# A change to a kernel

A Trainium2 kernel in raw Bass. Each change is traced through the code before it is run; then its result is given, and at the end why.

## The inputs

From the reference program:

~~~python
kernel_name = 'mk_prb_d1_jaxref_r8_b42707'
_drawn_inputs = setup_inputs
def setup_inputs(seed: int=0):
    np.random.seed(seed)
    _w = jnp.asarray
    def _L0_attn_setup():
        import jax, jax.numpy as jnp
        import numpy as np
        B, T, D, R = (4, 256, 128, 32)
        key = jax.random.key(seed)
        kx, ku = jax.random.split(key)
        x = jax.random.normal(kx, (B, T, D), dtype=jnp.float32)
        U = jax.random.normal(ku, (D, R), dtype=jnp.float32) * 0.05
        return {'x': x, 'U': U}
    _L0_attn_in = _L0_attn_setup()
    def _L0_ffn_setup():
        import jax, jax.numpy as jnp
        import numpy as np
        B, S, H = (4, 256, 128)
        E, K = (8, 2)
        I_R, I_S = (4 * H, 8 * H)
        CAP_FACTOR = 1.25
        SCALE = 1.0
        key = jax.random.key(seed)
        ks = jax.random.split(key, 9)
        std = 0.02
        return {'x': jax.random.normal(ks[0], (B, S, H), jnp.float32), 'router_w': std * jax.random.normal(ks[1], (E, H), jnp.float32), 'rg': std * jax.random.normal(ks[2], (E, H, I_R), jnp.float32), 'ru': std * jax.random.normal(ks[3], (E, H, I_R), jnp.float32), 'rd': std * jax.random.normal(ks[4], (E, I_R, H), jnp.float32), 'sg': std * jax.random.normal(ks[5], (H, I_S), jnp.float32), 'su': std * jax.random.normal(ks[6], (H, I_S), jnp.float32), 'sd': std * jax.random.normal(ks[7], (I_S, H), jnp.float32)}
    _L0_ffn_in = _L0_ffn_setup()
    _d = {'L0_attn_x': _L0_attn_in['x'], 'L0_attn_U': _L0_attn_in['U'], 'L0_ffn_router_w': _L0_ffn_in['router_w'], 'L0_ffn_rg': _L0_ffn_in['rg'], 'L0_ffn_ru': _L0_ffn_in['ru'], 'L0_ffn_rd': _L0_ffn_in['rd'], 'L0_ffn_sg': _L0_ffn_in['sg'], 'L0_ffn_su': _L0_ffn_in['su'], 'L0_ffn_sd': _L0_ffn_in['sd']}
    _x0 = _d['L0_attn_x']
    _d['L0_attn_x'] = jax.random.normal(jax.random.fold_in(jax.random.key(seed), 1), (4, 512, 128), dtype=_x0.dtype)
    del _x0
    return _d
def setup_inputs(seed=0):
    import zlib
    import numpy as np
    out = dict(_drawn_inputs(seed))
    spreads = {}
    factors = {'L0_attn_U': 8.0,
     'L0_ffn_router_w': 8.0,
     'L0_ffn_rg': 8.0,
     'L0_ffn_ru': 8.0,
     'L0_ffn_rd': 8.0,
     'L0_ffn_sg': 6.802,
     'L0_ffn_su': 6.762,
     'L0_ffn_sd': 6.765}
    for name, (base, spread) in spreads.items():
        noise = np.random.default_rng([zlib.crc32(name.encode()), seed]).standard_normal(out[name].shape)
        drawn = base * np.exp(spread * noise) if base else spread * noise
        out[name] = jnp.asarray(drawn.astype(out[name].dtype))
    for name, factor in factors.items():
        out[name] = (out[name] * factor).astype(out[name].dtype)
    return out
~~~

## The kernel

This version passes the check below. Parts that the changes do not touch are left out, as marked.

~~~python
from contextlib import ExitStack
import concourse.bass as bass
from concourse import mybir
ALU = mybir.AluOpType
ACT = mybir.ActivationFunctionType
AX_X = mybir.AxisListType.X
F32 = mybir.dt.float32
F32R = mybir.dt.float32r
BF16 = mybir.dt.bfloat16
I32 = mybir.dt.int32
P = 128
LN_EPS = 1e-5
RMS_EPS = 1.1920928955078125e-07
CAP_FACTOR = 1.25
TOP_K = 2
def moe_attention_kernel(nc, x_in, U_in, rw_in, rg_in, ru_in, rd_in, sg_in, su_in, sd_in, out):
    B, S, D = x_in.shape
    R = U_in.shape[1]
    E, _, IR = rg_in.shape
    IS = sg_in.shape[1]
    assert D == P and S == 512 and R == 32 and TOP_K == 2
    T = B * S
    NT = T // P
    TG = S // P
    CAP = max(int(CAP_FACTOR * T / E), 1)
    CR = IR // P
    CS = IS // P
# ... lines 28 to 30 left out
    PASSES = [(0,), (1, 2, 3)]
    pass_of = [i for i, gs in enumerate(PASSES) for _ in gs]
    assert len(pass_of) == B
    WARMING = 60
# ... lines 35 to 42 stand in the diff
    JOBS = [("block", 1), ("expert", 0), ("block", 2)] + [("expert", e) for e in range(1, E)] + [("block", B - 1)]
    ORDER = [(*job, c) for job in [("block", 0)] + JOBS for c in range(CS if job[0] == "block" else CR)]
    LAST = len(ORDER) - 1
# ... lines 46 to 59 left out
    def closing_chunk(job):
        kind, i = job
        return at[kind, i, (CS if kind == "block" else CR) - 1]
# ... lines 63 to 78 left out
    with ExitStack() as ctx:
        def sb(name, shape, dt=F32):
            return ctx.enter_context(nc.sbuf_tensor(name, shape, dt))
        def sem(name):
            return ctx.enter_context(nc.semaphore(name))
# ... lines 84 to 86 left out
        xn = row1[:, :, 2:RW]
        xn_ones = row1[:, :, 2:RW + 1]
        xnT_hi = sb("xnT_hi", [P, T], F32R)
        xnT_lo = sb("xnT_lo", [P, T], F32R)
        ident = sb("ident", [P, P])
# ... lines 92 to 111 left out
        assert CAP % (2 * R) == 0 and (E - 1) * CAP < 256 * 2 * R
# ... lines 113 to 115 left out
        U_raw = sb("U_raw", [P, R])
        UW_hi = sb("UW_hi", [P, 3 * R + E], F32R)
        UW_lo = sb("UW_lo", [P, 3 * R + E], F32R)
        U_hi, U_lo = [t[:, 0:3 * R].rearrange("p (j r) -> p j r", j=3) for t in (UW_hi, UW_lo)]
        rw_hi, rw_lo = [t[:, 3 * R:3 * R + E] for t in (UW_hi, UW_lo)]
        yL = sb("yL", [P, T], F32R)
        yR = sb("yR", [P, T], F32R)
        rden = sb("rden", [P, NT])
        stats = sb("stats", [P, NT, 6])
# ... lines 125 to 134 stand in the diff
        z = sb("z", [P, NT, E])
        z2 = sb("z2", [P, NT, E])
        key = sb("key", [P, NT, E])
# ... lines 138 to 154 left out
        sw_raw = sb("sw_raw", [P, 2, IS])
        sw_hi = sb("sw_hi", [P, 2, IS], F32R)
        sw_lo = sb("sw_lo", [P, 2, IS], F32R)
# ... lines 158 to 191 left out
        with ExitStack() as room:
            probs = room.enter_context(nc.sbuf_tensor("probs", [P, 2, TG, S], F32))
            ysq = room.enter_context(nc.sbuf_tensor("ysq", [P, S], F32))
            norm_parts = room.enter_context(nc.sbuf_tensor("norm_parts", [P, S], F32R))
            lgT = room.enter_context(nc.sbuf_tensor("lgT", [P, S], F32))
# ... lines 197 to 201 left out
        bank = [ctx.enter_context(nc.psum_tensor(f"bank{i}", [P, 512], F32)) for i in range(8)]
        gate_b = [bank[0], bank[2]]
        up_ring = [bank[1], bank[3], bank[4]]
        down_b = [bank[4], bank[5]]
        sums_b = bank[5]
        turn_b = [bank[6], bank[7]]
        end_score_b = [bank[7], bank[6], bank[0], bank[4]]
        end_att_b = [bank[2], bank[1], bank[3], bank[7]]
        end_turn_b = bank[6]
        def score_bank(b, j):
# ... lines 212 to 218 stand in the diff
        first_down_b = down_b[1]
        LR = slice(3 * R, 3 * R + E)
        FIRST_BANKS = [(0, 1), (2, 3), (4, 5), (6, 7), (1, 2), (1, 2), (3, 0), (1, 2)]
# ... lines 222 to 225 left out
        def y_source(g):
            return y_kept if g == 2 else y_b[g]
        def gate_bank(q):
            return bank[FIRST_BANKS[q][0]] if q < FIRST else gate_b[(q - FIRST) % 2]
        def up_bank(q):
            return bank[FIRST_BANKS[q][1]] if q < FIRST else up_ring[(q - FIRST) % 3]
        rw_ps = bank[7][:, 2 * P:2 * P + E]
        assert 4 * E == P // B
        lg_ps = bank[0][:, :].rearrange("p (j g i) -> p j g i", j=TG, g=B)[:, :, :, 0:E]
        rank_cols = slice(NT * 2 * E, NT * 3 * E)
        rank_ps = bank[0][:, rank_cols].rearrange("p (e t) -> p e t", e=E)
        tot_ps = bank[0][:, NT * 3 * E:NT * 4 * E]
# ... lines 238 to 240 left out
        sw_loaded = [sem(f"sw_loaded{h}") for h in range(CS // 2)]
# ... lines 242 to 252 left out
        out_written = sem("out_written")
        pool_step = sem("pool_step")
        ids_set, ident_set, consts = sem("ids_set"), sem("ident_set"), sem("consts")
# ... lines 256 to 263 stand in the diff
        lgT_zeroed = sem("lgT_zeroed")
        rw_turned, rw_hi_s, rw_ready = sem("rw_turned"), sem("rw_hi_s"), sem("rw_ready")
        U_hi_s, U_ready = sem("U_hi_s"), sem("U_ready")
        xnT_turned, xnT_hi_s, xnT_ready = sem("xnT_turned"), sem("xnT_hi_s"), sem("xnT_ready")
# ... lines 268 to 271 left out
        y_done, y_hi_s, y_ready = sem("y_done"), sem("y_hi_s"), sem("y_ready")
# ... lines 273 to 276 left out
        m2_ready, e2_asked, e2_ready = sem("m2_ready"), sem("e2_asked"), sem("e2_ready")
        sel_ready, rank_done = sem("sel_ready"), sem("rank_done")
        pos_ready = sem("pos_ready")
# ... lines 280 to 286 stand in the diff
        gate_done, chunk_done = sem("gate_done"), sem("chunk_done")
        silu_ready, hid_ready = sem("silu_ready"), sem("hid_ready")
        first_down, turned = sem("first_down"), sem("turned")
# ... lines 290 to 306 left out
        def _(sp):
            def load_expert_weights(e, s):
                sp.dma_start(ew_raw[:, s, 0, :], rg_in[e]).then_inc(ew_loaded[s], 16)
                sp.dma_start(ew_raw[:, s, 1, :], ru_in[e]).then_inc(ew_loaded[s], 16)
# ... lines 311 to 313 left out
            def load_slots(e):
# ... lines 315 to 318 left out
                sp.dma_start(xg[0:TAIL, e % XB, 2, :], rows[2 * P:CAP, :]).then_inc(xg_loaded[s], 16)
            def load_x(g):
                sp.dma_start(acc[:, TG * g:TG * g + TG, :], x_v[g]).then_inc(x_in_s[g], 16)
            def load_shared(h, first, last):
                cols = slice(2 * P * first, 2 * P * last)
                sp.dma_start(sw_raw[:, 0, cols], sg_in[:, cols]).then_inc(sw_loaded[h], 16)
                sp.dma_start(sw_raw[:, 1, cols], su_in[:, cols]).then_inc(sw_loaded[h], 16)
            sp.dma_start(acc[:, 0:2, :], x_v[0][:, 0:2, :]).then_inc(x_in_s[0], 16)
# ... lines 327 to 330 left out
            sp.dma_start(U_raw[:, :], U_in).then_inc(U_loaded, 16)
            load_shared(2, 2, 3)
            load_shared(3, 3, 4)
            sp.wait_ge(fill_set, 1)
            sp.wait_ge(fill_zeroed, 1)
            sp.dma_start(slots_dram.rearrange("(p a) d -> p a d", p=P),
                         fill[:, :].rearrange("p (o d) -> p o d", o=1).to_broadcast([P, E * CAP // P, RW])
                         ).then_inc(slots_emptied, 16)
            sp.dma_start(sd[:, :, :], sd_in.rearrange("(c p) d -> p c d", p=P)).then_inc(sd_loaded, 16)
            sp.wait_ge(xn_ready, B)
# ... lines 341 to 348 stand in the diff
            sp.dma_start(routed_dram.rearrange("(p a) d -> p a d", p=P),
                         fill[:, 2:RW].rearrange("p (o d) -> p o d", o=1).to_broadcast([P, 2 * T // P, D])
                         ).then_inc(routed_zeroed, 16)
            def next_expert_weights(e):
                wait_expert_weights(sp, e - 2)
                load_expert_weights(e, e % 2)
            def next_down(e):
                wait_expert_down_weights(sp, e - 2)
                load_down(e, e % 2)
            def next_slots(e):
                before = e - XB
                sp.wait_ge(eo_written[before % 2], 48 * (before // 2 + 1))
                load_slots(e)
            def load_routed(k):
                for g in range(B):
                    sp.dma_start(routed[:, k, TG * g:TG * g + TG, :].rearrange("p t d -> p (t d)"), routed_v[k, g]
                                 ).then_inc(routed_loaded[k][g], 16)
            for e in range(2, 5):
                next_expert_weights(e)
                next_down(e)
                if e == 2:
                    sp.wait_ge(scattered[0], 16 * NT)
                    sp.wait_ge(xg_padded, 1)
                    load_slots(0)
            sp.wait_ge(scattered[1], 16 * NT)
# ... lines 374 to 385 left out
            for i in range(2):
                sp.wait_ge(eo_written[i], 48 * ((E - i) // 2))
            load_routed(0)
            sp.wait_ge(eo_written[1], 48 * (E // 2))
            load_routed(1)
            for g in range(B - 1):
                sp.wait_ge(summed, B + g + 1)
                sp.dma_start(out_v[g], acc[:, TG * g:TG * g + TG, :]).then_inc(out_written, 16)
            for h in range(2):
                sp.wait_ge(att_added, 2 * (B - 1) + 2 * (h + 1))
                sp.dma_start(out_v[B - 1][:, 2 * h:2 * h + 2, :],
                             acc[:, TG * (B - 1) + 2 * h:TG * (B - 1) + 2 * h + 2, :]).then_inc(out_written, 16)
            sp.wait_ge(out_written, 16 * (B + 1))
        @block.gpsimd
        def _(pool):
# ... lines 401 to 420 left out
            los = ident[:, NR].rearrange("p (i k) -> p i k", k=4)
            after(G.tensor_tensor(lo_rows[:, :], los[:, :, 1], los[:, :, 2], ALU.add))
            after(G.tensor_tensor(lo_pairs[:, :], lo_rows[:, 0:2], lo_rows[:, 2:4], ALU.add))
            after(G.tensor_tensor(minus_lo[:, :], lo_pairs[:, 0:1], lo_pairs[:, 1:2], ALU.add))
            G.tensor_scalar(minus_lo[:, :], minus_lo[:, :], -1.0, None, ALU.mult)
# ... lines 426 to 433 left out
            def split_shared(i):
                cols = slice(2 * P * i, 2 * P * (i + 1))
                pool.wait_ge(sw_hi_s, i + 1)
                G.tensor_tensor(sw_lo[:, :, cols], sw_raw[:, :, cols], sw_hi[:, :, cols].bitcast(F32),
                                ALU.subtract).then_inc(sw_ready, 1)
            def normalize(g):
                t = TG * g + ON_DVE[g]
# ... lines 441 to 455 stand in the diff
            G.tensor_tensor(rms[:, :], std[:, :], rstd[:, 1, :], ALU.mult).then_inc(rms_ready, 1)
            split_shared(3)
            def route_places():
                G.tensor_copy(row1[:, :, 1].bitcast(I32), place_i[:, 0, :])
                after(G.tensor_copy(row2[:, :, 1].bitcast(I32), place_i[:, 1, :]))
            def route_gap():
                pool.wait_ge(m2_ready, 1)
                after(G.tensor_tensor(gap[:, :], m2[:, :], m1[:, :], ALU.subtract))
                G.tensor_scalar(gap[:, :], gap[:, :], -87.5, None, ALU.max).then_inc(e2_asked, 1)
            def route_weights():
                pool.wait_ge(e2_ready, 1)
                G.tensor_scalar(top_w[:, :], th[:, :], -0.5, 0.5, ALU.mult, ALU.add)
                after(G.tensor_tensor(shares[:, :, :], swaps[:, 0:2, :],
                                      e2[:, :].rearrange("p (o t) -> p o t", o=1).to_broadcast([P, 2, NT]), ALU.mult))
                after(G.tensor_tensor(shares[:, :, :], shares[:, :, :], swaps[:, 1:3, :], ALU.add))
                G.tensor_tensor(row1[:, :, 0], top_w[:, :], shares[:, 0, :], ALU.mult)
                after(G.tensor_tensor(row2[:, :, 0], top_w[:, :], shares[:, 1, :], ALU.mult))
            def route_in_order():
                pool.wait_ge(second_ready, 1)
                after(G.tensor_tensor(behind[:, :], i1, i2, ALU.subtract))
                after(G.tensor_scalar(behind[:, :], behind[:, :], 0.0, None, ALU.max))
                G.tensor_tensor(in_order[:, 0, :], i1, behind[:, :], ALU.subtract)
                G.tensor_tensor(in_order[:, 1, :], i2, behind[:, :], ALU.add).then_inc(order_ready, 1)
# ... lines 479 to 491 left out
            pool.wait_ge(xn_ready, B)
            pool.wait_ge(xn_ready_act, B)
# ... lines 494 to 501 left out
            def split_weights(e):
                pool.wait_ge(ew_hi_s, 2 * (e + 1))
                hi, lo = weights_of(e)
                G.tensor_tensor(lo, ew_raw[:, e % 2, :, :], hi.bitcast(F32), ALU.subtract).then_inc(ew_split_pool, 1)
            def split_down_weights(e):
                pool.wait_ge(rd_hi_s, e + 1)
                hi, lo = down_weights_of(e)
                G.tensor_tensor(lo, rd_raw[:, e % 2, :, :], hi.bitcast(F32), ALU.subtract).then_inc(rd_split_pool, 1)
# ... lines 510 to 524 left out
                if e + RD < E:
                    split_down_weights(e + RD)
        @block.scalar
        def _(act):
# ... lines 529 to 536 stand in the diff
                    last = C.activation(xn[:, t, :], acc[:, t, :], ACT.Identity, bias=nmr[:, t:t + 1],
# ... lines 538 to 545 stand in the diff
                C.copy(yR[0:3 * R, cols], y_source(g)[0:3 * R, :]).then_inc(y_hi_s, 1)
            def keep_y():
                act.wait_ge(y_done, 3)
                C.copy(y_kept[0:3 * R, :], y_b[2][0:3 * R, :]).then_inc(y_kept_s, 1)
            def square_y(g):
                own, copy = slice(R * g, R * g + R), slice(R * min(g, 2), R * min(g, 2) + R)
                if g == 2:
                    act.wait_ge(y_kept_s, 1)
                else:
                    act.wait_ge(y_done, g + 1)
                C.activation(ysq[own, :], y_source(g)[copy, :], ACT.Square).then_inc(ysq_ready, 1)
            def copy_logits(g):
                act.wait_ge(y_done, g + 1)
                C.copy(lgT[R * g:R * g + E, :], y_b[g][LR, :]).then_inc(lgT_copied, 1)
            def n_hi():
                act.wait_ge(n_done, 1)
                C.copy(norm_parts[NR, :], norm_b[NR, :]).then_inc(nhi_ready, 1)
            def n_left(g):
                act.wait_ge(norm_split, 1)
                C.activation(yL[NR, S * g:S * g + S], norm_parts[NR, :].bitcast(F32), ACT.Identity,
                             bias=first_two[g][NR, :], scale=last_two[g][NR, :]).then_inc(yL_ready, 1)
            def first_n_right():
                C.activation(yR[NR, 0:S], norm_parts[NR, :].bitcast(F32), ACT.Identity,
                             bias=last_two[0][NR, :], scale=first_two[0][NR, :]).then_inc(first_yR, 1)
# ... lines 570 to 579 left out
            def silu_chunk(q):
                act.wait_ge(gate_done, q + 1)
# ... lines 582 to 584 left out
                C.activation(silu[:, q % 2, 0:n], gate_bank(q)[:, 0:n], ACT.Silu).then_inc(silu_ready, 1)
            def split_hi(q):
# ... lines 587 to 590 left out
                C.copy(hid_hi[:, w % PARTS, 0:n], up_bank(q)[:, 0:n]).then_inc(hid_hi_s, 1)
            def copy_out(job):
# ... lines 593 to 595 left out
                C.copy(turned_out[:, 0:width(q)], sums_b[:, 0:width(q)]).then_inc(out_copied, 1)
            def round_weights(e, w):
                if w == 0:
                    act.wait_ge(ew_loaded[e % 2], 32 * (e // 2 + 1))
                    if e >= EW:
                        act.wait_ge(chunk_done, at["expert", e - EW, CR - 1] + 1)
                    elif e >= 3:
                        act.wait_ge(att_done, 2 * (B - 1))
                C.copy(weights_of(e)[0][:, w, :], ew_raw[:, e % 2, w, :]).then_inc(ew_hi_s, 1)
            def round_down_weights(e):
                act.wait_ge(rd_loaded[e % 2], 16 * (e // 2 + 1))
                if e == 1:
                    act.wait_ge(chunk_done, CS)
# ... lines 609 to 613 left out
                C.copy(down_weights_of(e)[0], rd_raw[:, e % 2, :, :]).then_inc(rd_hi_s, 1)
            def slots_hi(e):
                act.wait_ge(xg_turned, e + 1)
                if e >= 2:
                    act.wait_ge(chunk_done, at["expert", e - 2, CR - 1] + 1)
                C.copy(xgT_hi[:, e % 2, :], turn_b[0][:, 0:CAP]).then_inc(xg_hi_s, 1)
            def round_shared(i):
                cols = slice(2 * P * i, 2 * P * (i + 1))
                act.wait_ge(sw_loaded[i], 32)
# ... lines 623 to 638 stand in the diff
            silu_chunk(0)
            normalize(1)
            silu_chunk(1)
            normalize(2)
            turned_hi(1)
            silu_chunk(2)
            normalize(3)
            silu_chunk(3)
            turned_hi(2)
            silu_chunk(4)
            turned_hi(3)
            round_shared(3)
# ... lines 651 to 667 left out
            C.activation(th[:, :], gap[:, :], ACT.Tanh, scale=0.5).then_inc(e2_ready, 1)
# ... lines 669 to 681 left out
            C.copy(sd_hi, sd[:, :, :]).then_inc(sd_hi_s, 1)
# ... lines 683 to 724 left out
        def _(dve):
            steps = [0]
            V = nc.vector
            def mark(ins):
                steps[0] += 1
                ins.then_inc(dve_step, 1)
            def settle():
                dve.wait_ge(dve_step, steps[0])
# ... lines 733 to 738 stand in the diff
            for g in range(B):
                V.memset(half[R * g:R * g + R, 4 * g:4 * g + 4], -0.5)
                if g > 0:
                    V.memset(half[R * g:R * g + R, 0:4 * g], 0.0)
                if g < B - 1:
                    V.memset(half[R * g:R * g + R, 4 * g + 4:4 * B], 0.0)
# ... lines 745 to 748 left out
            def stats_of(g):
                dve.wait_ge(x_in_s[g], 16)
                for t in range(TG * g, TG * g + TG):
                    if t == 2:
# ... lines 753 to 769 stand in the diff
            def rstd_of(gs):
                ts = slice(TG * gs[0], TG * (gs[-1] + 1))
# ... lines 772 to 781 stand in the diff
                                       op0=ALU.mult, op1=ALU.mult).then_inc(nmr_ready, 1)
            def normalize(g):
# ... lines 784 to 795 stand in the diff
            ids_twice = e_ids[:, :].rearrange("p (o t e) -> p o t e", o=1, t=1).to_broadcast([P, 2, NT, E])
            experts_in_order = in_order[:, :, :].rearrange("p k (t o) -> p k t o", o=1).to_broadcast([P, 2, NT, E])
            def route_logits():
                dve.wait_ge(lg_done, 1)
                V.tensor_tensor(z[:, :, :].rearrange("p (g j) e -> p j g e", g=B),
                                lg_ps,
                                rms[:, :].rearrange("p (g j o) -> p j g o", g=B, o=1
                                                    ).to_broadcast([P, TG, B, E]), ALU.mult).then_inc(logits_read, 1)
                dve.wait_ge(logits_read, 1)
                mark(V.tensor_reduce(m1[:, :], z[:, :, :], AX_X, ALU.max))
            def route_first():
                settle()
                then(V.tensor_tensor(key[:, :, :], z[:, :, :], per_token(m1[:, :]), ALU.is_lt))
                then(V.scalar_tensor_tensor(out=z2[:, :, :], in0=key[:, :, :], scalar=float(E), in1=ids,
                                            op0=ALU.mult, op1=ALU.add))
                then(V.tensor_reduce(i1, z2[:, :, :], AX_X, ALU.min))
                mark(V.tensor_tensor(chosen[:, 0, :, :], ids, per_token(i1), ALU.is_equal))
            def route_next():
                settle()
                then(V.scalar_tensor_tensor(out=z2[:, :, :], in0=chosen[:, 0, :, :], scalar=-1e38, in1=z[:, :, :],
# ... lines 816 to 833 left out
            def copy_last_logits():
                dve.wait_ge(lgT_zeroed, 1)
                dve.wait_ge(y_done, B)
                V.tensor_copy(lgT[R * (B - 1):R * (B - 1) + E, :], y_b[B - 1][LR, :]).then_inc(lgT_copied, 1)
            def route_slots():
# ... lines 839 to 841 left out
                V.tensor_tensor(pos[:, :, :], incl[:, :, :], rank_ps, ALU.add).then_inc(pos_ready, 1)
# ... lines 843 to 848 left out
                V.scalar_tensor_tensor(out=slot_i[:, :, :], in0=over[:, :, :], scalar=float(NO_SLOT),
                                       in1=slot_f[:, :, :], op0=ALU.mult, op1=ALU.max).then_inc(slots_ready, 1)
            def y_lo(g):
                cols = slice(S * g, S * g + S)
# ... lines 853 to 856 left out
                V.tensor_tensor(yL[2 * R:3 * R, cols], ps[2 * R:3 * R, :],
                                yR[2 * R:3 * R, cols].bitcast(F32), ALU.subtract).then_inc(y_lo_s, 1)
            def n_lo():
                dve.wait_ge(nhi_ready, 1)
                V.scalar_tensor_tensor(out=norm_parts[NR, :], in0=norm_parts[NR, :].bitcast(F32),
                                       scalar=minus_lo[NR, 0:1], in1=norm_b[NR, :],
                                       op0=ALU.mult, op1=ALU.add).then_inc(norm_split, 1)
# ... lines 864 to 868 left out
            def add_attention(b, h):
# ... lines 870 to 873 left out
                for r in range(2):
                    last = V.scalar_tensor_tensor(out=acc[:, t + r, :], in0=o[:, r, 0:D],
                                                  scalar=rden[:, t + r:t + r + 1], in1=acc[:, t + r, :],
                                                  op0=ALU.mult, op1=ALU.add)
                last.then_inc(att_added, 1)
            def mult_chunk(q):
                kind, i, c = ORDER[q]
                n, up = width(q), up_bank(q)
                dve.wait_ge(silu_ready, q + 1)
                dve.wait_ge(chunk_done, q + 1)
                hid = up[:, 0:n] if q in nth_split else hid_s[:, c, :]
                V.tensor_tensor(hid, up[:, 0:n], silu[:, q % 2, 0:n], ALU.mult).then_inc(hid_ready, 1)
            def split_lo(q):
                w, n = nth_split[q], width(q)
                dve.wait_ge(hid_hi_s, w + 1)
                V.tensor_tensor(hid_lo[:, w % PARTS, 0:n], up_bank(q)[:, 0:n],
                                hid_hi[:, w % PARTS, 0:n].bitcast(F32), ALU.subtract).then_inc(hid_split, 1)
# ... lines 891 to 895 left out
            def split_down_weights(e):
                dve.wait_ge(rd_hi_s, e + 1)
                hi, lo = down_weights_of(e)
                V.tensor_tensor(lo, rd_raw[:, e % 2, :, :], hi.bitcast(F32), ALU.subtract).then_inc(rd_split_dve, 1)
            def slots_lo(e):
                dve.wait_ge(xg_hi_s, e + 1)
                V.tensor_tensor(xgT_lo[:, e % 2, :], turn_b[0][:, 0:CAP],
                                xgT_hi[:, e % 2, :].bitcast(F32), ALU.subtract).then_inc(xg_ready, 1)
            def block_sum(b):
# ... lines 905 to 912 left out
                V.tensor_tensor(a, source[:, :], a, ALU.add).then_inc(block_added, 1)
            def expert_out(e):
# ... lines 915 to 917 left out
                V.tensor_tensor(eo[:, e % 2, :, :], turn_b[1][:, 0:3 * D].rearrange("p (r d) -> p r d", r=3),
                                xg[:, e % XB, :, 0:1].to_broadcast([P, 3, D]), ALU.mult).then_inc(eo_ready, 1)
            def end_block_sum():
                dve.wait_ge(turned, len(JOBS))
                a = acc[:, TG * (B - 1):NT, :].rearrange("p t d -> p (t d)")
                V.tensor_tensor(a, end_turn_b[:, :], a, ALU.add).then_inc(block_added, 1)
            def end_attention(i):
                dve.wait_ge(att_done, 2 * (B - 1) + i + 1)
                o, t = end_att_b[i], TG * (B - 1) + i
                then(V.reciprocal(rden[:, t:t + 1], o[:, D:D + 1]))
                V.scalar_tensor_tensor(out=acc[:, t, :], in0=o[:, 0:D], scalar=rden[:, t:t + 1], in1=acc[:, t, :],
                                       op0=ALU.mult, op1=ALU.add).then_inc(att_added, 1)
            def add_routed(k, g):
# ... lines 931 to 933 left out
                ts = slice(TG * g, TG * g + TG)
                V.tensor_tensor(acc[:, ts, :], routed[:, k, ts, :], acc[:, ts, :], ALU.add).then_inc(summed, 1)
            stats_of(0)
            variances_of(PASSES[0])
# ... lines 938 to 955 stand in the diff
            turned_lo(1)
            mult_chunk(2)
            turned_lo(2)
            mult_chunk(3)
            turned_lo(3)
# ... lines 961 to 989 left out
            V.tensor_tensor(sd_lo, sd[:, :, :], sd_hi.bitcast(F32), ALU.subtract).then_inc(sd_split, 1)
            for q in range(FIRST, len(ORDER)):
# ... lines 992 to 1031 left out
                elif kind == "block" and i == B - 1 and c >= CS - B:
                    add_routed(0, c - (CS - B))
# ... lines 1034 to 1043 left out
        def _(pe):
            M = nc.tensor.matmul
            def parts(o, w_hi, w_lo, m_hi, m_lo):
                M(o, w_hi, m_hi, start=True, stop=False)
                M(o, w_hi, m_lo, start=False, stop=False)
                return M(o, w_lo, m_hi, start=False, stop=True)
            def warm(n):
# ... lines 1051 to 1056 stand in the diff
                pe.wait_ge(xn_ready_pool, by_pool[g])
                if g == 1:
                    pe.wait_ge(silu_ready, 1)
                elif g == 2:
                    pe.wait_ge(hid_ready, 2)
                elif g == 3:
                    pe.wait_ge(xnT_ready, 2)
                for j in range(TG):
                    last = nc.tensor.transpose(tokens_b[g][:, P * j:P * j + P], xn[:, TG * g + j, :],
                                               ident[:, :])
                last.then_inc(xnT_turned, 1)
            def turn_logits():
                pe.wait_ge(lgT_copied, B)
                pe.wait_ge(xnT_ready, B)
                for j in range(TG):
                    last = nc.tensor.transpose(bank[0][:, P * j:P * j + P], lgT[:, P * j:P * j + P], ident[:, :])
# ... lines 1073 to 1087 stand in the diff
            def scores(b):
                pe.wait_ge(y_lo_s, b + 1)
                pe.wait_ge(yL_ready, b + 1)
# ... lines 1091 to 1101 left out
                for j in range(TG):
                    if b == 0:
                        pe.wait_ge(hid_ready, CS)
                    elif b < B - 1:
                        pe.wait_ge(prob_ready, TG * (b - 1) + j + 1)
                    M(score_bank(b, j)[:, :], yL[0:NR.stop, S * b + P * j:S * b + P * j + P],
                      yR[0:NR.stop, S * b:S * b + S], start=True, stop=True).then_inc(score_done, 1)
            def attend(b, h):
# ... lines 1110 to 1116 left out
                for i in range(2 * h, 2 * h + 2):
                    for j in range(TG):
                        last = M(down_b[h][:, (D + 1) * (i % 2):(D + 1) * (i % 2 + 1)],
                                 probs_of(b)[:, j, P * i:P * i + P], xn_ones[:, TG * b + j, :],
                                 start=(j == 0), stop=(j == TG - 1))
                last.then_inc(att_done, 1)
            def end_attend(i, js):
# ... lines 1124 to 1127 left out
                for j in js:
                    pe.wait_ge(prob_ready, TG * b + j + 1)
                    last = M(end_att_b[i][:, 0:D + 1], probs_of(b)[:, j, P * i:P * i + P], xn_ones[:, TG * b + j, :],
                             start=(j == 0), stop=(j == TG - 1))
                if TG - 1 in js:
                    last.then_inc(att_done, 1)
            def ranks():
# ... lines 1135 to 1139 left out
                M(tot_ps.rearrange("p (e t) -> p e t", e=E), ones_bf[:, :], s, start=True, stop=True).then_inc(rank_done, 1)
            def up_chunk(q, w_hi, w_lo, m_hi, m_lo, between=None, last_part=None):
                n, up = width(q), up_bank(q)
                if q == 4:
                    pe.wait_ge(hid_ready, 1)
                elif q == 6:
                    pe.wait_ge(xnT_ready, 3)
# ... lines 1147 to 1150 left out
                gate = gate_bank(q)[:, 0:n]
# ... lines 1152 to 1157 left out
                M(gate, w_lo(0), m_hi, start=False, stop=True).then_inc(gate_done, 1)
# ... lines 1159 to 1175 left out
                    pe.wait_ge(hid_split, nth_split[q - 3] + 1)
                else:
                    pe.wait_ge(hid_ready, q - 2)
# ... lines 1179 to 1204 stand in the diff
            def down_tile(o, i, cs=range(CS)):
                for c in cs:
                    last = M(o, hid_s[:, c, P * i:P * i + P], sd[:, c, :],
                             start=(c == 0), stop=(c == CS - 1))
                return last
# ... lines 1210 to 1216 left out
            def down_first_tiles():
                pe.wait_ge(hid_ready, CS)
                down_tile(first_down_b[:, 0:D], 0, range(BEGUN, CS))
                for i in range(1, TG - 1):
                    down_tile(first_down_b[:, D * i:D * i + D], i)
            def down_last_tile(cs):
                i = TG - 1
                last = down_tile(first_down_b[:, D * i:D * i + D], i, cs)
                if CS - 1 in cs:
                    last.then_inc(first_down, 1)
            def down_chunk(q):
# ... lines 1228 to 1230 left out
                if kind == "block":
                    w_hi, w_lo, close = sd_hi[:, c, :], sd_lo[:, c, :], c == CS - 1
                    pe.wait_ge(sd_split, 1)
                else:
                    hi, lo = down_weights_of(i)
                    w_hi, w_lo, close = hi[:, c, :], lo[:, c, :], c == CR - 1
# ... lines 1237 to 1244 left out
                M(sums_b[:, 0:n], w_lo, hid_hi[:, w % PARTS, 0:n], start=False, stop=close).then_inc(parts_used, 1)
            def turn_out(job):
# ... lines 1247 to 1257 left out
                for i in range(TG if JOBS[job][0] == "block" else 3):
                    last = nc.tensor.transpose(out_turn_bank(job)[:, P * i:P * i + P],
                                               turned_out[:, P * i:P * i + P], ident[:, :])
                last.then_inc(turned, 1)
            def turn_slots(e):
# ... lines 1263 to 1267 left out
                for r in range(3):
                    last = nc.tensor.transpose(turn_b[0][:, P * r:P * r + P], xg[:, e % XB, r, 2:RW], ident[:, :])
                last.then_inc(xg_turned, 1)
# ... lines 1271 to 1275 left out
                         lambda m: lo[:, m, P * c:P * c + P], xgT_hi[:, e % 2, :], xgT_lo[:, e % 2, :])
            pe.wait_ge(ones_set, 1)
            warm(WARMING)
# ... lines 1279 to 1285 stand in the diff
            up_of_block(0, 2)
            up_of_block(0, 3)
            turn(1)
            up_of_block(0, 4)
            turn(2)
            pe.wait_ge(U_ready, 1)
            project(0)
            turn(3)
# ... lines 1294 to 1362 left out
~~~

## The check

Each version is built for the chip and then run in the instruction-level simulator with its race detector on. The run must end, and the outputs must be finite and agree with the reference within bounds. A version can fail by a data race, a semaphore race, a deadlock, NaN or inf, wrong values, a read of memory that it has not written, or a refusal by the build. The simulator fills memory that was never written with NaN and refuses most reads of bytes that still belong to an earlier tile. The race detector takes semaphore waits and drains, with what follows from them, as order. Queue order serves between TensorE's matmuls and transposes, except in the row-tile case below; on another engine it does not order a compute instruction's write after an earlier compute instruction's read, whatever the distance. It also counts as data races, when nothing orders them, two engines on one PSUM bank and 32-partition quadrant, reads included; two matmuls from different row tiles of one tiling mode into one bank and quadrant; and two Pool instructions in which different Q7 cores both read or both write the same 16 partitions, the cores being counted from each operand's start partition. A wait on an engine's compute instruction covers its earlier compute instructions. Most reads of SBUF or PSUM bytes last written under another tensor's name are refused, padding included.

## Change 1, to the kernel above

~~~diff
--- before.py
+++ after.py
@@ -35,8 +35,8 @@
     EARLY = B - 1
     RW = D + 2
     XB = 5
-    ON_DVE = [2, 3, 2, 2]
-    ON_POOL = [1, 0, 1, 1]
+    ON_DVE = [3, 3, 2, 2]
+    ON_POOL = [0, 0, 1, 1]
     by_pool = [sum(ON_POOL[:g + 1]) for g in range(B)]
     WIDE = range(1, B)
     NR = slice(3 * R, 3 * R + 4 * B)
@@ -125,10 +125,12 @@
         mv = sb("mv", [P, NT, 2])
         ve = sb("ve", [P, 2, NT])
         root = sb("root", [P, 2, NT])
-        nw_a = sb("nw_a", [P, 2, NT])
-        nw_b = sb("nw_b", [P, 2, NT])
-        nw_c = sb("nw_c", [P, 2, NT])
+        nw_a = sb("nw_a", [P, 2 * NT])
+        nw_b = sb("nw_b", [P, 2 * NT])
+        nw_c = sb("nw_c", [P, 2 * NT])
         rstd = sb("rstd", [P, 2, NT])
+        quarter_eps = sb("quarter_eps", [P, 2])
+        ve_flat, root_flat, rstd_flat = [t[:, :, :].rearrange("p k t -> p (k t)") for t in (ve, root, rstd)]
         nmr = sb("nmr", [P, NT])
         std = sb("std", [P, NT])
         rms = sb("rms", [P, NT])
@@ -212,7 +214,8 @@
             return end_score_b[j] if b == B - 1 else bank[j]
         def out_turn_bank(job):
             return end_turn_b if job == len(JOBS) - 1 else turn_b[1]
-        tokens_b = [bank[6], bank[0], bank[3], bank[0]]
+        first_tokens_b = [bank[6], bank[7]]
+        tokens_b = [None, bank[0], bank[3], bank[0]]
         y_b = [bank[4], bank[6], bank[5], bank[7]]
         assert B * R == P
         norm_b = bank[6]
@@ -256,8 +259,9 @@
         fill_set, fill_zeroed = sem("fill_set"), sem("fill_zeroed")
         ones_set, slot0_set = sem("ones_set"), sem("slot0_set")
         dve_step = sem("dve_step")
-        ve_ready = sem("ve_ready")
+        eps_set, mv_ready = sem("eps_set"), sem("mv_ready")
         root_ready = sem("root_ready")
+        first_pair, first_turned, first_lo = sem("first_pair"), sem("first_turned"), sem("first_lo")
         rstd_ready, nmr_ready = sem("rstd_ready"), sem("nmr_ready")
         xn_ready = sem("xn_ready")
         xn_ready_act, xn_ready_pool = sem("xn_ready_act"), sem("xn_ready_pool")
@@ -280,7 +284,7 @@
         slots_ready = sem("slots_ready")
         score_done, prob_ready = sem("score_done"), sem("prob_ready")
         att_done, att_added = sem("att_done"), sem("att_added")
-        sw_hi_s, sw_ready, sw_ready_dve = sem("sw_hi_s"), sem("sw_ready"), sem("sw_ready_dve")
+        sw_hi_s, sw_ready = sem("sw_hi_s"), sem("sw_ready")
         ew_hi_s, ew_split_dve, ew_split_pool = sem("ew_hi_s"), sem("ew_split_dve"), sem("ew_split_pool")
         rd_hi_s, rd_split_dve, rd_split_pool = sem("rd_hi_s"), sem("rd_split_dve"), sem("rd_split_pool")
         xg_turned, xg_hi_s, xg_ready = sem("xg_turned"), sem("xg_hi_s"), sem("xg_ready")
@@ -341,8 +345,7 @@
             sp.wait_ge(xn_ready_act, B)
             sp.wait_ge(xn_ready_pool, by_pool[B - 1])
             sp.dma_start(row2[:, :, 2:RW], xn).then_inc(row2_copied, 16)
-            sp.wait_ge(sw_ready, CS // 2 - 1)
-            sp.wait_ge(sw_ready_dve, 1)
+            sp.wait_ge(sw_ready, CS // 2)
             for e in range(2):
                 load_expert_weights(e, e)
                 load_down(e, e)
@@ -441,15 +444,14 @@
                 pool.wait_ge(rstd_ready, pass_of[g] + 1)
                 G.tensor_scalar(xn[:, t, :], acc[:, t, :], mv[:, t, 0:1], rstd[:, 0, t:t + 1],
                                 ALU.subtract, ALU.mult).then_inc(xn_ready_pool, 1)
-            normalize(0)
             split_shared(0)
             split_shared(1)
+            split_shared(2)
             pool.wait_ge(U_hi_s, 1)
             pool.wait_ge(rstd_ready, len(PASSES))
             for j in range(3):
                 last = G.tensor_tensor(U_lo[:, j, :], U_raw[:, :], U_hi[:, j, :].bitcast(F32), ALU.subtract)
             last.then_inc(U_ready, 1)
-            pool.wait_ge(sw_ready_dve, 1)
             normalize(2)
             normalize(3)
             after(G.tensor_tensor(std[:, :], ve[:, 0, :], rstd[:, 0, :], ALU.mult))
@@ -529,8 +531,12 @@
             C = nc.scalar
             def root_of(gs):
                 ts = slice(TG * gs[0], TG * (gs[-1] + 1))
-                act.wait_ge(ve_ready, pass_of[gs[0]] + 1)
-                C.activation(root[:, :, ts], ve[:, :, ts], ACT.Sqrt, scale=0.25).then_inc(root_ready, 1)
+                act.wait_ge(mv_ready, pass_of[gs[0]] + 1)
+                last = C.activation(root[:, 0, ts], mv[:, ts, 1], ACT.Sqrt, scale=0.25, bias=quarter_eps[:, 0:1])
+                if gs is PASSES[-1]:
+                    last = C.activation(root[:, 1, :], mv[:, :, 1], ACT.Sqrt, scale=0.25 * (1.0 + RMS_EPS),
+                                        bias=quarter_eps[:, 1:2])
+                last.then_inc(root_ready, 1)
             def normalize(g):
                 act.wait_ge(nmr_ready, pass_of[g] + 1)
                 for t in range(TG * g + ON_DVE[g] + ON_POOL[g], TG * g + TG):
@@ -538,8 +544,12 @@
                                         scale=rstd[:, 0, t:t + 1])
                 last.then_inc(xn_ready_act, 1)
             def turned_hi(g):
-                act.wait_ge(xnT_turned, g + 1)
+                act.wait_ge(xnT_turned, g)
                 C.copy(xnT_hi[:, S * g:S * g + S], tokens_b[g][:, :]).then_inc(xnT_hi_s, 1)
+            def first_turned_hi(h):
+                cols = slice(2 * P * h, 2 * P * (h + 1))
+                act.wait_ge(first_turned, h + 1)
+                C.copy(xnT_hi[:, cols], first_tokens_b[h][:, 0:2 * P]).then_inc(xnT_hi_s, 1)
             def y_hi(g):
                 cols = slice(S * g, S * g + S)
                 C.copy(yL[0:3 * R, cols], y_source(g)[0:3 * R, :])
@@ -623,16 +633,19 @@
                 C.copy(sw_hi[:, :, cols], sw_raw[:, :, cols]).then_inc(sw_hi_s, 1)
             act.dma_start(acc[:, 2:TG, :], x_v[0][:, 2:TG, :]).then_inc(x_second_half, 16)
             act.dma_start(rw_raw[:, :], rw_in).then_inc(rw_loaded, 16)
+            act.wait_ge(eps_set, 1)
             root_of(PASSES[0])
+            round_shared(0)
             normalize(0)
-            round_shared(0)
-            turned_hi(0)
+            first_turned_hi(0)
+            first_turned_hi(1)
             round_shared(1)
             act.wait_ge(U_loaded, 16)
             for j in range(3):
                 last = C.copy(U_hi[:, j, :], U_raw[:, :])
             last.then_inc(U_hi_s, 1)
             act.wait_ge(rw_turned, 1)
+            act.wait_ge(xnT_ready, 1)
             C.copy(rw_hi, rw_ps).then_inc(rw_hi_s, 1)
             round_shared(2)
             root_of(PASSES[1])
@@ -733,6 +746,8 @@
             def then(ins):
                 mark(ins)
                 settle()
+            V.memset(quarter_eps[:, 0:1], 0.25 * LN_EPS)
+            V.memset(quarter_eps[:, 1:2], 0.25 * LN_EPS * RMS_EPS).then_inc(eps_set, 1)
             V.memset(fill[:, 0:1], 0.0)
             V.memset(fill[:, 2:RW], 0.0).then_inc(fill_zeroed, 1)
             V.memset(ones_bf[:, :], 1.0).then_inc(ones_set, 1)
@@ -753,17 +768,21 @@
                         dve.wait_ge(x_second_half, 16)
                     last = V.bn_stats(stats[:, t, :], acc[:, t, :])
                 mark(last)
+            def flat_of(gs):
+                return slice(0, TG) if gs is PASSES[0] else slice(TG, 2 * NT)
             def variances_of(gs):
                 settle()
                 ts = slice(TG * gs[0], TG * (gs[-1] + 1))
                 for t in range(ts.start, ts.stop):
                     last = V.bn_aggr(mv[:, t, :], stats[:, t, :])
+                last.then_inc(mv_ready, 1)
+                dve.wait_ge(mv_ready, pass_of[gs[0]] + 1)
+                last = V.tensor_scalar(ve[:, 0, ts], mv[:, ts, 1], LN_EPS, None, ALU.add)
+                if gs is PASSES[-1]:
+                    last = V.tensor_scalar(ve[:, 1, :], mv[:, :, 1], 1.0 + RMS_EPS, LN_EPS * RMS_EPS, ALU.mult, ALU.add)
                 then(last)
-                V.tensor_scalar(ve[:, 0, ts], mv[:, ts, 1], LN_EPS, None, ALU.add)
-                V.tensor_scalar(ve[:, 1, ts], mv[:, ts, 1], 1.0 + RMS_EPS, LN_EPS * RMS_EPS, ALU.mult, ALU.add
-                                ).then_inc(ve_ready, 1)
-                dve.wait_ge(ve_ready, pass_of[gs[0]] + 1)
-                mark(V.reciprocal(nw_a[:, :, ts], ve[:, :, ts]))
+                fs = flat_of(gs)
+                mark(V.reciprocal(nw_a[:, fs], ve_flat[:, fs]))
             def split_router():
                 dve.wait_ge(rw_hi_s, 1)
                 V.tensor_tensor(rw_lo, rw_ps, rw_hi.bitcast(F32), ALU.subtract).then_inc(rw_ready, 1)
@@ -772,10 +791,11 @@
                 n = pass_of[gs[0]] + 1
                 dve.wait_ge(root_ready, n)
                 settle()
-                then(V.tensor_tensor(nw_b[:, :, ts], nw_a[:, :, ts], root[:, :, ts], ALU.mult))
-                then(V.scalar_tensor_tensor(out=nw_c[:, :, ts], in0=nw_b[:, :, ts], scalar=-4.0,
-                                            in1=root[:, :, ts], op0=ALU.mult, op1=ALU.mult))
-                V.scalar_tensor_tensor(out=rstd[:, :, ts], in0=nw_c[:, :, ts], scalar=3.0, in1=nw_b[:, :, ts],
+                fs = flat_of(gs)
+                then(V.tensor_tensor(nw_b[:, fs], nw_a[:, fs], root_flat[:, fs], ALU.mult))
+                then(V.scalar_tensor_tensor(out=nw_c[:, fs], in0=nw_b[:, fs], scalar=-4.0,
+                                            in1=root_flat[:, fs], op0=ALU.mult, op1=ALU.mult))
+                V.scalar_tensor_tensor(out=rstd_flat[:, fs], in0=nw_c[:, fs], scalar=3.0, in1=nw_b[:, fs],
                                        op0=ALU.add, op1=ALU.mult).then_inc(rstd_ready, 1)
                 dve.wait_ge(rstd_ready, n)
                 V.scalar_tensor_tensor(out=nmr[:, ts], in0=mv[:, ts, 0], scalar=-1.0, in1=rstd[:, 0, ts],
@@ -784,12 +804,19 @@
                 for t in range(TG * g, TG * g + ON_DVE[g]):
                     last = V.tensor_scalar(xn[:, t, :], acc[:, t, :], mv[:, t, 0:1], rstd[:, 0, t:t + 1],
                                            ALU.subtract, ALU.mult)
+                    if t == 1:
+                        last.then_inc(first_pair, 1)
                 last.then_inc(xn_ready, 1)
             def turned_lo(g):
                 cols = slice(S * g, S * g + S)
-                dve.wait_ge(xnT_hi_s, g + 1)
+                dve.wait_ge(xnT_hi_s, g + 2)
                 V.tensor_tensor(xnT_lo[:, cols], tokens_b[g][:, :], xnT_hi[:, cols].bitcast(F32),
                                 ALU.subtract).then_inc(xnT_ready, 1)
+            def first_turned_lo(h):
+                cols = slice(2 * P * h, 2 * P * (h + 1))
+                dve.wait_ge(xnT_hi_s, h + 1)
+                V.tensor_tensor(xnT_lo[:, cols], first_tokens_b[h][:, 0:2 * P], xnT_hi[:, cols].bitcast(F32),
+                                ALU.subtract).then_inc((first_lo, xnT_ready)[h], 1)
             def per_token(ap):
                 return ap.rearrange("p (t o) -> p t o", o=1).to_broadcast([P, NT, E])
             ids = e_ids[:, :].rearrange("p (o e) -> p o e", o=1).to_broadcast([P, NT, E])
@@ -938,18 +965,15 @@
             rstd_of(PASSES[0])
             normalize(0)
             stats_of(1)
+            first_turned_lo(0)
+            first_turned_lo(1)
             stats_of(2)
-            turned_lo(0)
             stats_of(3)
             variances_of(PASSES[1])
             split_router()
             rstd_of(PASSES[1])
             normalize(1)
             mult_chunk(0)
-            third = slice(4 * P, 6 * P)
-            dve.wait_ge(sw_hi_s, 3)
-            V.tensor_tensor(sw_lo[:, :, third], sw_raw[:, :, third], sw_hi[:, :, third].bitcast(F32), ALU.subtract
-                            ).then_inc(sw_ready_dve, 1)
             normalize(2)
             mult_chunk(1)
             normalize(3)
@@ -1051,6 +1075,17 @@
                 with pe.Fori(0, n, 5):
                     for _ in range(5):
                         M(bank[0][:, 0:P], ones_bf[:, :], ones_bf[:, :], start=True, stop=True)
+            def turn_first():
+                for h in range(2):
+                    if h == 0:
+                        pe.wait_ge(first_pair, 1)
+                    else:
+                        pe.wait_ge(xn_ready, 1)
+                        pe.wait_ge(xn_ready_act, 1)
+                    for j in range(2 * h, 2 * h + 2):
+                        last = nc.tensor.transpose(first_tokens_b[h][:, P * (j % 2):P * (j % 2) + P], xn[:, j, :],
+                                                   ident[:, :])
+                    last.then_inc(first_turned, 1)
             def turn(g):
                 pe.wait_ge(xn_ready, g + 1)
                 pe.wait_ge(xn_ready_act, g + 1)
@@ -1073,15 +1108,18 @@
                 last.then_inc(lg_done, 1)
             def project(g):
                 cols = slice(S * g, S * g + S)
-                pe.wait_ge(xnT_ready, g + 1)
+                pe.wait_ge(xnT_hi_s, g + 2)
                 if g == 0:
                     pe.wait_ge(silu_ready, 3)
                 elif g == 1:
                     pe.wait_ge(silu_ready, 4)
                 else:
                     pe.wait_ge(hid_ready, g + 1)
-                parts(y_b[g][0:3 * R + E, :], UW_hi[:, :], UW_lo[:, :], xnT_hi[:, cols], xnT_lo[:, cols]
-                      ).then_inc(y_done, 1)
+                y = y_b[g][0:3 * R + E, :]
+                M(y, UW_hi[:, :], xnT_hi[:, cols], start=True, stop=False)
+                M(y, UW_lo[:, :], xnT_hi[:, cols], start=False, stop=False)
+                pe.wait_ge(xnT_ready, g + 1)
+                M(y, UW_hi[:, :], xnT_lo[:, cols], start=False, stop=True).then_inc(y_done, 1)
             def norms():
                 pe.wait_ge(ysq_ready, B)
                 M(norm_b[NR, :], half[:, :], ysq[:, :], start=True, stop=True).then_inc(n_done, 1)
@@ -1179,26 +1217,29 @@
                 parts(up[:, 0:n], w_hi(1), w_lo(1), m_hi, m_lo).then_inc(chunk_done, 1)
             def first_chunk():
                 w_hi, w_lo = sw_hi[:, :, 0:P], sw_lo[:, :, 0:P]
-                m_hi, m_lo = xnT_hi[:, 0:S], xnT_lo[:, 0:S]
-                gate, up = gate_bank(0)[:, :], up_bank(0)[:, :]
                 pe.wait_ge(sw_hi_s, 1)
-                pe.wait_ge(xnT_hi_s, 1)
-                M(gate, w_hi[:, 0, :], m_hi, start=True, stop=False)
-                M(up, w_hi[:, 1, :], m_hi, start=True, stop=False)
-                pe.wait_ge(sw_ready, 1)
-                M(gate, w_lo[:, 0, :], m_hi, start=False, stop=False)
-                M(up, w_lo[:, 1, :], m_hi, start=False, stop=False)
-                pe.wait_ge(xnT_ready, 1)
-                M(gate, w_hi[:, 0, :], m_lo, start=False, stop=True).then_inc(gate_done, 1)
-                M(up, w_hi[:, 1, :], m_lo, start=False, stop=True).then_inc(chunk_done, 1)
+                for h in range(2):
+                    cols = slice(2 * P * h, 2 * P * (h + 1))
+                    m_hi, m_lo = xnT_hi[:, cols], xnT_lo[:, cols]
+                    gate, up = gate_bank(0)[:, cols], up_bank(0)[:, cols]
+                    pe.wait_ge(xnT_hi_s, h + 1)
+                    M(gate, w_hi[:, 0, :], m_hi, start=True, stop=False)
+                    M(up, w_hi[:, 1, :], m_hi, start=True, stop=False)
+                    pe.wait_ge(sw_ready, 1)
+                    M(gate, w_lo[:, 0, :], m_hi, start=False, stop=False)
+                    M(up, w_lo[:, 1, :], m_hi, start=False, stop=False)
+                    pe.wait_ge((first_lo, xnT_ready)[h], 1)
+                    gate_last = M(gate, w_hi[:, 0, :], m_lo, start=False, stop=True)
+                    up_last = M(up, w_hi[:, 1, :], m_lo, start=False, stop=True)
+                    if h == 1:
+                        gate_last.then_inc(gate_done, 1)
+                        up_last.then_inc(chunk_done, 1)
             def up_of_block(b, c, between=None):
                 pe.wait_ge(xnT_ready, b + 1)
                 last_part = None
-                if b == 0 and c // 2 == 2:
-                    pe.wait_ge(sw_hi_s, 3)
-                    last_part = lambda: pe.wait_ge(sw_ready_dve, 1)
-                elif b == 0:
-                    pe.wait_ge(sw_ready, min(c // 2 + 1, 3))
+                if b == 0:
+                    pe.wait_ge(sw_hi_s, c // 2 + 1)
+                    last_part = lambda: pe.wait_ge(sw_ready, c // 2 + 1)
                 up_chunk(at["block", b, c], lambda m: sw_hi[:, m, P * c:P * c + P],
                          lambda m: sw_lo[:, m, P * c:P * c + P],
                          xnT_hi[:, S * b:S * b + S], xnT_lo[:, S * b:S * b + S], between, last_part)
@@ -1279,7 +1320,7 @@
             pe.wait_ge(consts, 1)
             pe.wait_ge(rw_loaded, 16)
             nc.tensor.transpose(rw_ps, rw_raw[:, :], ident[0:E, 0:E]).then_inc(rw_turned, 1)
-            turn(0)
+            turn_first()
             warm(10)
             first_chunk()
             up_of_block(0, 1)
~~~

### Trace

1. The diff, in order.
- `ON_DVE = [3,3,2,2]`, `ON_POOL = [0,0,1,1]`, so `by_pool = [0,0,1,2]`.
- `nw_a/b/c` become flat `[P,32]`; `quarter_eps [P,2]` and three flat views are new.
- `first_tokens_b` is banks 6 and 7; `tokens_b[0]` is None.
- Semaphores `ve_ready` and `sw_ready_dve` go; `eps_set`, `mv_ready`, `first_pair`, `first_turned` and `first_lo` come.
- SP waits `sw_ready` 4 in place of 3 plus the DVE one.
- Pool drops `normalize(0)` and a wait, and gains `split_shared(2)`.
- ACT takes roots from `mv` with a bias; `turned_hi` waits `g`; `first_turned_hi` and a wait on `xnT_ready` are new.
- DVE has the variance and root code reshaped, `turned_lo` waiting `g + 2`, `first_turned_lo`, and the third shared split removed.
- PE gets `turn_first`, a reordered `project`, a halved `first_chunk` and new `up_of_block` waits.

2. Are all token tiles normalized once? Group 0: DVE has tiles 0, 1, 2 and ACT starts at 0+3+0 = 3. Group 1: DVE has 4, 5, 6 and ACT has 7. Group 2: DVE has 8, 9, Pool has 10 and ACT has 11. Group 3 is the same. Pool calls only `normalize(2)` and `normalize(3)`, giving `xn_ready_pool` = 2, which SP's `by_pool[B - 1]` = 2 matches. `turn(1)` waits 0, and no Pool tile exists there.

3. ACT reads `acc` tile 3, loaded by its own DMA. `stats_of` waits `x_second_half` at t == 2, and ACT waits `nmr_ready`, a later DVE increment, so the load is ordered before the read.

4. Statistics. Pass 0: `bn_aggr` for 0..3, the last increments `mv_ready` to 1, and both DVE and ACT wait on it. ACT writes `root[:, 0, 0:4]`. DVE writes `ve[:, 0, 0:4]`, then `then(last)` settles and the reciprocal covers flat 0:4. Does pass 0 read any unwritten `ve[:, 1]`? Flat 0:4 is k = 0 only, so it does not.

5. Pass 1: `flat_of` gives 4:32, which is k=0 tiles 4..15 plus k=1 tiles 0..15. `ve[:, 0, 4:16]` and `ve[:, 1, :]` are written, and so are `root[:, 0, 4:16]` and `root[:, 1, :]`; `gs is PASSES[-1]` holds, because calls pass `PASSES[1]` itself. `root_ready` rides on the second activation, which covers the first. `rstd_flat[4:32]` does not touch the 0:4 values that group 0 reads. Every byte has a writer.

6. Values: sqrt(0.25·var + 0.25·eps) equals half the root of `ve`, as the old root did; the second has scale 0.25(1+RMS_EPS) and bias 0.25·LN_EPS·RMS_EPS, again the same quantity. The bias is a `[P,1]` SBUF operand, which ACTIVATE accepts. Both memsets precede `eps_set`, and ACT waits for it. Pool's later `std` reads `ve` after `rstd_ready` 2, a DVE increment after the `ve` writes.

7. `turn_first`: h=0 waits `first_pair`, incremented at t == 1, covering tiles 0 and 1. For other groups t starts at 4, so it is raised once. h=1 waits `xn_ready` 1 (tile 2) and `xn_ready_act` 1 (tile 3). Transposes go to columns 0:256 of bank 6, then bank 7.

8. Bank 7 also holds `rw_ps` at columns 256:264. Can ACT read it while PE writes tokens there? ACT reaches `C.copy(rw_hi, rw_ps)` only after `act.wait_ge(xnT_ready, 1)`. That increment is DVE's `first_turned_lo(1)`, after its own read of bank 7 and, through `xnT_hi_s` 2 and `first_turned` 2, after PE's writes. So neither PE nor DVE is on bank 7 then. DVE's `split_router` waits `rw_hi_s`. The router data survives: a starting TensorE write clears bits, not data.

9. Banks 6 and 7 otherwise: ACT's half 1 read (bank 7) may overlap DVE's half 0 read (bank 6), which are different banks. On each bank DVE waits for ACT's `xnT_hi_s`. PE's next use of them is chunk 3, after `up_of_block` waits `xnT_ready` 1, which covers both DVE reads. The wait that keeps chunk 3 off the router read would be in left-out lines of `up_chunk`; the router read stays at the same place in DVE order.

10. Counts. `xnT_hi_s` goes 1, 2 for halves, 3, 4, 5 for groups 1..3: `turned_lo(1)` waits 3, `turned_lo(3)` waits 5. `xnT_turned` now counts groups 1..3 and `turned_hi(g)` waits g. `xnT_ready` is still one per group, since half 0 goes to `first_lo`.

11. `first_chunk`: does the second `start=True` spoil the first half? Half 0 gets its three products in both banks before half 1 starts. The Trainium skill's PSUM page says `first_mm` clears the bank's bits and keeps data, so the closed columns 0:256 remain. Half 1's own bits are set by its first matmul. `gate_done` and `chunk_done` come only at h == 1, so ACT and DVE do not read banks 0 and 1 mid-way. Operands wait on `xnT_hi_s` h+1, `sw_ready` 1, then `first_lo` or `xnT_ready`.

12. `project(g)`: hi products wait `xnT_hi_s` g+2, the lo product `xnT_ready` g+1. Was the moved wait guarding a bank? Bank 4 is guarded by `silu_ready` 3 (chunk 2 gate), bank 6 by 4 (chunk 3 gate), bank 5 by `hid_ready` 3 and bank 7 by 4. All those waits remain in front. `UW_lo` at g=0: PE waits `U_ready`, raised by Pool after `rstd_ready` 2, which DVE raises after `split_router`; the router part is covered too.

13. Shared weights: Pool alone now increments `sw_ready`, in order 0, 1, 2, 3. `up_of_block` waits `sw_hi_s` c//2+1, and its `last_part` waits `sw_ready` c//2+1. The place that calls `last_part` is left out; it already had to precede the first use of `w_lo` for c = 4, 5, and the argument form is unchanged. SP's 4 covers the last split, and Pool's program has four.

14. Removed waits: Pool's on `sw_ready_dve` guarded the DVE split, which is gone; `normalize` still waits `rstd_ready`. DVE's on `sw_hi_s` 3 went with its only reader.

15. Deadlock walk. PE `turn_first` needs DVE `normalize(0)` and ACT tile 3. ACT does root, shared 0, tile 3, both halves and shared 1, then U. DVE frees `xnT_ready` 1 before `split_router`, so ACT reaches `rw_hi`, shared 2 and root 1. Pool does splits 0, 1, 2 with those, then U_lo after `rstd_ready` 2. PE's chunk 4 needs `sw_ready` 3, which precedes Pool's U wait. `project(0)` needs `silu_ready` 3; ACT needs `turned_hi(1)` first, from `turn(1)`, already issued. `round_shared(3)` follows `turned_hi(3)`, whose `turn(3)` depends on no fourth piece. No cycle closes.

16. Space and semaphores: 8 bytes more before padding, and a net three more semaphores. Neither total can be formed from the printed lines.

17. The riskiest new access is the token half placed in bank 7 beside `rw_ps`; `act.wait_ge(xnT_ready, 1)` closes it. Next is the second start in banks 0 and 1, closed by finishing half 0 first. No fault was found; what remains is hidden users of renumbered semaphores and the semaphore total. The forecast is a pass.

Verdict before the run: it passes the check (chance of passing: 87 in 100).

### Result

The version passed the check.

## Why change 1 passed

A near version failed with a data race:

~~~text
PsumBankConflict: PSUM bank conflict (core 0): Activation READ(bank6) and the earlier PE WRITE(bank6) both use PSUM bank 6, partitions 0-31, and nothing orders them: the earlier instruction is PE instruction #65 and engine Activation is only synchronized with PE instructions through #63.
Prior Instruction I-1660 :  PE Matmult out=[dt.float32@bank6_set+384:[[512, 128], [1, 128]]] in=[dt.float32@ident_set:[[128, 128], [1, 128]], dt.float32@row1_set+395:[[2096, 128], [1, 128]]] start_tensor_calc=True stop_tensor_calc=True is_transpose=True tile_size=(128, 128) tile_position=(0, 0)  update:S[first_turned]++1
[cut]
~~~

From that version to this one:

~~~diff
--- before.py
+++ after.py
@@ -215,5 +215,6 @@
         def out_turn_bank(job):
             return end_turn_b if job == len(JOBS) - 1 else turn_b[1]
-        tokens_b = [bank[6], bank[0], bank[3], bank[0]]
+        first_tokens_b = [bank[6], bank[7]]
+        tokens_b = [None, bank[0], bank[3], bank[0]]
         y_b = [bank[4], bank[6], bank[5], bank[7]]
         assert B * R == P
@@ -549,5 +550,5 @@
                 cols = slice(2 * P * h, 2 * P * (h + 1))
                 act.wait_ge(first_turned, h + 1)
-                C.copy(xnT_hi[:, cols], tokens_b[0][:, cols]).then_inc(xnT_hi_s, 1)
+                C.copy(xnT_hi[:, cols], first_tokens_b[h][:, 0:2 * P]).then_inc(xnT_hi_s, 1)
             def y_hi(g):
                 cols = slice(S * g, S * g + S)
@@ -645,4 +646,5 @@
             last.then_inc(U_hi_s, 1)
             act.wait_ge(rw_turned, 1)
+            act.wait_ge(xnT_ready, 1)
             C.copy(rw_hi, rw_ps).then_inc(rw_hi_s, 1)
             round_shared(2)
@@ -814,5 +816,5 @@
                 cols = slice(2 * P * h, 2 * P * (h + 1))
                 dve.wait_ge(xnT_hi_s, h + 1)
-                V.tensor_tensor(xnT_lo[:, cols], tokens_b[0][:, cols], xnT_hi[:, cols].bitcast(F32),
+                V.tensor_tensor(xnT_lo[:, cols], first_tokens_b[h][:, 0:2 * P], xnT_hi[:, cols].bitcast(F32),
                                 ALU.subtract).then_inc((first_lo, xnT_ready)[h], 1)
             def per_token(ap):
@@ -1082,5 +1084,6 @@
                         pe.wait_ge(xn_ready_act, 1)
                     for j in range(2 * h, 2 * h + 2):
-                        last = nc.tensor.transpose(tokens_b[0][:, P * j:P * j + P], xn[:, j, :], ident[:, :])
+                        last = nc.tensor.transpose(first_tokens_b[h][:, P * (j % 2):P * (j % 2) + P], xn[:, j, :],
+                                                   ident[:, :])
                     last.then_inc(first_turned, 1)
             def turn(g):
~~~

The risk was splitting group 0's transposes into two halves while the readers start on half 0. In the near version both halves sat in `tokens_b[0]`, bank 6. `first_turned_hi(0)` waits only for `first_turned` 1, so ACT could read bank 6 while PE still wrote half 1. The message names that write: `bank6_set+384` is j = 3, carrying `first_turned`++, and nothing orders it with the Activation read. Different columns do not help: both the checker's message and the Trainium skill's PSUM page count by bank and 32-partition quadrant.

Here `first_tokens_b = [bank[6], bank[7]]` with `P * (j % 2)` puts half 1 in bank 7, so a half's readers and the next half's writes use different banks. Within each bank, ACT waits for PE through `first_turned`, and DVE waits for ACT through `xnT_hi_s`.

Bank 7 also holds `rw_ps` at columns 256 to 263, clear of the tokens' 0 to 255. ACT's copy of it could meet DVE's read of half 1; `act.wait_ge(xnT_ready, 1)` closes that, since `first_turned_lo(1)` makes that increment. A version without that wait alone was not run.

On a chip. No chip run of this version is shown, and a pass in the simulator leaves that open.

The trace in hindsight. Steps 7 to 9 decide it: halves in separate banks, DVE behind ACT on each, and the router read held by `act.wait_ge(xnT_ready, 1)`. Step 8's "neither PE nor DVE is on bank 7 then" is proved there for the token writes and DVE's read only. Chunk 3's up product also goes to bank 7 (`FIRST_BANKS[3]` is (6, 7)) and waits on the same `xnT_ready` 1, so its order with the router reads rests on left-out lines, as step 9 admits. Step 13 rests on the unseen place where `last_part` is called, step 16 on unseen totals. The pass settles those three doubts for the checker. Recounted and right: `by_pool` 0, 0, 1, 2; `xnT_hi_s` up to 5; `sw_ready` 4; net three semaphores.

To carry over. When a PSUM tile's production is split so that another engine reads the first part early, give the parts separate banks (or quadrants), and then check every other tenant of the newly used bank, reads against reads included.
